# A change to a kernel

A Trainium2 kernel in raw Bass. Each change is traced through the code before it is run; then its result is given, and at the end why.

## The inputs

The reference program's inputs, by name, type and shape:

~~~text
L0_attn_x: float32 [16, 256, 128]
L0_attn_w_in: float32 [384, 128]
L0_attn_w_out: float32 [128, 128]
L0_ffn_gate_w: float32 [8, 128]
L0_ffn_wg: float32 [8, 128, 176]
L0_ffn_wu: float32 [8, 128, 176]
L0_ffn_wd: float32 [8, 176, 128]
L0_ffn_swg: float32 [128, 352]
L0_ffn_swu: float32 [128, 352]
L0_ffn_swd: float32 [352, 128]
L1_attn_Wq: float32 [128, 128]
L1_attn_bq: float32 [128]
L1_attn_Wk: float32 [128, 128]
L1_attn_bk: float32 [128]
L1_attn_Wv: float32 [128, 128]
L1_attn_bv: float32 [128]
L1_attn_Wo: float32 [128, 128]
L1_attn_bo: float32 [128]
L1_attn_rel_bias: float32 [16, 257]
L1_ffn_wqkv: float32 [2, 128, 1536]
L1_ffn_q_scale: float32 [2, 64]
L1_ffn_k_scale: float32 [2, 64]
L1_ffn_wo: float32 [2, 512, 128]
L1_ffn_ln_g: float32 [2, 128]
L1_ffn_ln_b: float32 [2, 128]
L1_ffn_w1: float32 [2, 128, 682]
L1_ffn_b1: float32 [2, 682]
L1_ffn_w2: float32 [2, 341, 128]
L1_ffn_b2: float32 [2, 128]
~~~

## The kernel

This version passes the check below. Parts that the changes do not touch are left out, as marked.

~~~python
import numpy as np
import concourse.bass as bass
from concourse import mybir
from contextlib import ExitStack
F32 = mybir.dt.float32
F32R = mybir.dt.float32r
BF16 = mybir.dt.bfloat16
I32 = mybir.dt.int32
ALU = mybir.AluOpType
ACT = mybir.ActivationFunctionType
AX = mybir.AxisListType
P = 128
NBATCH, SEQ = 16, 256
TPB = SEQ // P
NT = NBATCH * TPB
H, D = 16, 8
WIN = 64
NE, INTER, SHARED = 8, 176, 352
ROUTED = NE * INTER
FEAT = ROUTED + SHARED
FH, FD = 8, 64
INNER = FH * FD
HID = 341
DEPTH = 2
# ... lines 25 to 35 left out
def shape_constants():
# ... lines 37 to 40 left out
    bias = slopes[None, :, None] * delta[:, None, :].astype(np.float32)
    l0_table = np.where(valid[:, :, None, :], bias[:, None], MASKED).astype(np.float32)
    half = np.arange(0, FD, 2, dtype=np.float32)
# ... lines 44 to 66 left out
def build_kernel(nc, t, out):
    ctx = ExitStack()
    with ctx:
        X = ctx.enter_context(nc.sbuf_tensor("X", [P, NT, P], F32))
        Y = ctx.enter_context(nc.sbuf_tensor("Y", [P, NT, P], F32))
        S = ctx.enter_context(nc.sbuf_tensor("S", [P, NT, P], F32))
        ident = ctx.enter_context(nc.sbuf_tensor("ident", [P, P], F32))
        ps = ctx.enter_context(nc.psum_tensor("ps", [P, 8, 512], F32))
        skew = nc.dram_tensor("skew_scratch", (H, 512), F32, kind="Internal").ap()
        stats = ctx.enter_context(nc.sbuf_tensor("ln1_stats", [P, NT, 6], F32))
        with ExitStack() as early:
# ... lines 78 to 81 left out
            experts_loaded = early.enter_context(nc.semaphore("experts_loaded"))
            front(nc, t, ps, X, Y, ident, wgu, wd, sel, experts_loaded, skew, wparts)
            window_attention(nc, "a0", t, ps, ident, Y, S)
            experts(nc, t, ps, ident, X, Y, S, wparts, (wgu, wd, sel, experts_loaded), stats)
        weights = inner_weights(nc, ctx)
        with ExitStack() as late:
            table = late.enter_context(nc.sbuf_tensor("a1_table", [P, TPB, H, SEQ], F32))
            table_loaded = late.enter_context(nc.semaphore("a1_table_loaded"))
# ... lines 90 to 97 stand in the diff
        sp.dma_start(table[:, tile], src).then_inc(loaded, 16)
def inner_weights(nc, ctx):
    sb = lambda n, s: ctx.enter_context(nc.sbuf_tensor("i_" + n, s, F32))
    NC = len(chunks(HID))
    return {
        "A": sb("A", [P, 2, NC, 512]),
        "scales": sb("scales", [P, DEPTH, 2, FD]),
        "wo": sb("wo", [P, DEPTH, 4, P]),
        "w1": sb("w1", [P, DEPTH, 2 * HID]),
        "w2": sb("w2", [P, DEPTH, NC, P]),
        "b1": sb("b1", [P, DEPTH, 2, NC]),
        "vecs": sb("vecs", [P, DEPTH, 2]),
        "qkv_loaded": ctx.enter_context(nc.semaphore("i_qkv_loaded")),
        "w_loaded": ctx.enter_context(nc.semaphore("i_w_loaded")),
# ... lines 112 to 114 left out
def load_inner_weights(sp, t, weights):
    scales, wo, w1, w2, b1, vecs = (weights[n] for n in ("scales", "wo", "w1", "w2", "b1", "vecs"))
    def load(dst, src):
        sp.dma_start(dst, src, allow_slow_non_contiguous=True).then_inc(weights["w_loaded"], 16)
    for l in range(DEPTH):
        sp.dma_start(raw_projections(weights)[:, l, :], t["L1_ffn_wqkv"][l]).then_inc(weights["qkv_loaded"], 16)
    for l in range(DEPTH):
# ... lines 122 to 128 left out
        for j in range(2):
            at = j * HID
# ... lines 131 to 149 left out
    return nc.scalar.activation(rstd, rstd, ACT.Exp, scale=-0.5)
# ... lines 151 to 158 left out
def front(nc, t, ps, X, Y, ident, wgu, wd, sel, experts_loaded, skew, wparts):
# ... lines 160 to 162 left out
    with ExitStack() as c:
        sb = lambda n, s, d=F32: c.enter_context(nc.sbuf_tensor("r_" + n, s, d))
        sem = lambda n: c.enter_context(nc.semaphore("r_" + n))
# ... lines 166 to 168 left out
        mean, var, rstd, shift, tmp = (sb(n, [P, NT]) for n in ("mean", "var", "rstd", "shift", "tmp"))
# ... lines 170 to 180 left out
        (ident_loaded, gate_loaded, rel_loaded, rel_ext, rel_out, var_done, seeded, refined, own_rows, other_rows, gate_T, gate_sb, x_T, x_sb,
         logits, shifted, exped) = map(sem, (
            "ident_loaded", "gate_loaded", "rel_loaded", "rel_ext", "rel_out", "var_done", "seeded", "refined", "own_rows", "other_rows", "gate_T",
            "gate_sb", "x_T", "x_sb", "logits", "shifted", "exped"))
        x_loaded = [sem(f"x_loaded{q}") for q in range(4)]
        block = c.enter_context(nc.Block())
        @block.sync
        def _(sp):
            xv = t["L0_attn_x"].rearrange("b (t p) e -> p (b t) e", p=P)
            for q in range(4):
                sp.dma_start(X[:, QT * q:QT * (q + 1), :], xv[:, QT * q:QT * (q + 1), :]).then_inc(x_loaded[q], 16)
            sp.dma_start(ident[:, :], t["c_ident"]).then_inc(ident_loaded, 16)
            sp.dma_start(gw[:, :], t["L0_ffn_gate_w"]).then_inc(gate_loaded, 16)
            sp.dma_start(desc[:, :], t["c_descending"]).then_inc(gate_loaded, 16)
            sp.dma_start(rel[:, :], t["L1_attn_rel_bias"]).then_inc(rel_loaded, 16)
            for j, (w, sw) in enumerate((("wg", "swg"), ("wu", "swu"))):
                sp.dma_start(wgu[:, j, 0:ROUTED].rearrange("p (e i) -> p e i", e=NE),
                             t["L0_ffn_" + w].rearrange("e h i -> h e i")).then_inc(experts_loaded, 16)
                sp.dma_start(wgu[:, j, ROUTED:FEAT], t["L0_ffn_" + sw]).then_inc(experts_loaded, 16)
            wdf = t["L0_ffn_wd"].rearrange("e i h -> (e i) h")
            sp.dma_start(wd[:, 0:NR, :], wdf.rearrange("(c p) h -> p c h", p=P)).then_inc(experts_loaded, 16)
            sp.dma_start(wd[:, NR:NR + full, :],
                         t["L0_ffn_swd"][0:full * P, :].rearrange("(c p) h -> p c h", p=P)).then_inc(experts_loaded, 16)
            sp.dma_start(wd[0:SHARED - full * P, NR + full, :], t["L0_ffn_swd"][full * P:SHARED, :]).then_inc(experts_loaded, 16)
            sp.dma_start(sel[:, :], t["c_select"]).then_inc(experts_loaded, 16)
            sp.wait_ge(rel_ext, 3)
            sp.dma_start(skew, ext[:, :]).then_inc(rel_out, 16)
            sp.wait_ge(rel_out, 16)
        @block.gpsimd
        def _(pool):
            pool.wait_ge(rel_loaded, 16)
            nc.gpsimd.tensor_copy(ext[:, 127:384], rel[:, :]).then_inc(rel_ext, 1)
            nc.gpsimd.tensor_copy(ext[:, 0:127], rel[:, 0:1].broadcast_to([H, 127])).then_inc(rel_ext, 1)
            nc.gpsimd.tensor_copy(ext[:, 384:512], rel[:, 256:257].broadcast_to([H, 128])).then_inc(rel_ext, 1)
        @block.tensor
        def _(pe):
            def transpose(i):
                pe.wait_ge(own_rows, i + 1)
                pe.wait_ge(other_rows, i + 1)
                if i >= 2:
                    pe.wait_ge(x_sb, i - 1)
                for k in range(4):
                    last = nc.tensor.transpose(ps[:, i % 2, k * P:(k + 1) * P], Y[:, 4 * i + k, :], ident[:, :])
                last.then_inc(x_T, 1)
            def multiply(i):
                pe.wait_ge(x_sb, i + 1)
                for k in range(4):
                    at = (4 * i + k) * NE
                    last = nc.tensor.matmul(ps[:, 2, at:at + NE], xT[:, i % 2, k * P:(k + 1) * P], gwT[:, :], start=True, stop=True)
                last.then_inc(logits, 1)
            pe.wait_ge(ident_loaded, 16)
            pe.wait_ge(gate_loaded, 32)
            nc.tensor.transpose(ps[:, 3, 0:NE], gw[:, :], ident[0:NE, 0:NE]).then_inc(gate_T, 1)
            pe.wait_ge(gate_sb, 1)
            for i in range(ROUNDS):
                transpose(i)
                if i:
                    multiply(i - 1)
            multiply(ROUNDS - 1)
        @block.scalar
        def _(act):
            def other_row(i):
                n = 4 * i + 3
                nc.scalar.activation(Y[:, n, :], X[:, n, :], ACT.Identity, bias=shift[:, n:n + 1], scale=rstd[:, n:n + 1]).then_inc(other_rows, 1)
            def keep_transposed(i):
                act.wait_ge(x_T, i + 1)
                if i >= 2:
                    act.wait_ge(logits, i - 1)
                nc.scalar.activation(xT[:, i % 2, :], ps[:, i % 2, :], ACT.Copy).then_inc(x_sb, 1)
            start_ln_exp(nc, act)
            act.wait_ge(gate_T, 1)
            nc.scalar.activation(gwT[:, :], ps[:, 3, 0:NE], ACT.Copy).then_inc(gate_sb, 1)
            act.wait_ge(var_done, 1)
            inverse_deviations(nc, act, rstd[:, :], var[:, :]).then_inc(seeded, 1)
            act.wait_ge(refined, 1)
            other_row(0)
            for i in range(ROUNDS):
                if i + 1 < ROUNDS:
                    other_row(i + 1)
                keep_transposed(i)
            act.wait_ge(shifted, 1)
            nc.scalar.activation(lg[:], lg[:], ACT.Exp).then_inc(exped, 1)
# ... lines 263 to 328 left out
def normalise(nc, name, X, Y, stats, loads):
    with ExitStack() as c:
        mean, var, rstd, shift, tmp = (c.enter_context(nc.sbuf_tensor(f"{name}_{n}", [P, NT], F32)) for n in (
            "mean", "var", "rstd", "shift", "tmp"))
        var_done, seeded, refined = (c.enter_context(nc.semaphore(f"{name}_{n}")) for n in ("var_done", "seeded", "refined"))
        block = c.enter_context(nc.Block())
        @block.sync
        def _(sp):
            loads(sp)
        @block.scalar
        def _(act):
            start_ln_exp(nc, act)
            act.wait_ge(var_done, 1)
            inverse_deviations(nc, act, rstd[:, :], var[:, :]).then_inc(seeded, 1)
            act.wait_ge(refined, 1)
            for n in range(0, NT, 2):
                nc.scalar.activation(Y[:, n, :], X[:, n, :], ACT.Identity, bias=shift[:, n:n + 1], scale=rstd[:, n:n + 1])
            act.drain()
        @block.vector
        def _(dve):
            variances(nc, dve, stats, mean[:, :], var[:, :], tmp[:, :]).then_inc(var_done, 1)
            dve.wait_ge(seeded, 1)
            refined_deviations(nc, dve, rstd[:, :], var[:, :], mean[:, :], tmp[:, :], shift[:, :]).then_inc(refined, 1)
            for n in range(1, NT, 2):
                nc.vector.tensor_scalar(Y[:, n, :], X[:, n, :], mean[:, n:n + 1], rstd[:, n:n + 1], ALU.subtract, ALU.mult)
            dve.drain()
def window_attention(nc, name, t, ps, ident, Y, S):
# ... lines 356 to 358 left out
    U = TPB * NU
    UNITS = NBATCH * U
    TILES = NBATCH * TPB
    PAD = WIN
    SCALE = float(1.0 / np.sqrt(np.float32(D)))
    NVT = 2
    KT = 1
    AHEAD, NBUF = (4, 6)
    QG = 4
    XX = HG // 2
    with ExitStack() as c:
        sb = lambda n, s: c.enter_context(nc.sbuf_tensor(name + '_' + n, s, F32))
        sem = lambda n: c.enter_context(nc.semaphore(name + '_' + n))
# ... lines 372 to 388 left out
        block = c.enter_context(nc.Block())
# ... lines 390 to 392 left out
        AT = {'xy': -7, 'qk': -6, 'v': 0}
        FIRST = AT['xy']
        DELAY = 4
        LAST = (NBATCH + DELAY - 1) * U + AT['xy'] + 1
# ... lines 397 to 401 left out
        def unit(n):
            T, u = (n // NU, n % NU)
            half, pair = (u % 2, u // 2)
            return (T // TPB, T % TPB, pair, half)
        def head(n, b, xx):
            _, _, pair, half = unit(n)
            return QG * (2 * half + b) + XX * pair + xx
        def after(eng, signal, count):
            if count > 0:
                eng.wait_ge(signal, count)
        @block.sync
        def _(sp):
            wi = t['L0_attn_w_in'].rearrange('(c p) e -> p c e', p=P)
            sp.dma_start(wnat[:, 0:3, :], wi).then_inc(w_loaded, 16)
            sp.dma_start(wnat[:, 3, :], t['L0_attn_w_out']).then_inc(w_loaded, 16)
            sp.dma_start(own[:, :], t['c_quad']).then_inc(b_loaded, 16)
            sp.dma_start(table[:], t['c_l0_table']).then_inc(b_loaded, 16)
            sp.wait_ge(w_loaded, NWL)
            sp.wait_ge(b_loaded, NBL)
# ... lines 421 to 451 left out
        def _(pe):
# ... lines 453 to 458 left out
            def job(n, kind, i):
# ... lines 460 to 473 left out
                else:
                    for v in range(NVT):
                        for k in range(TPB):
                            at = PAD + P * k - WIN * v
                            last = nc.tensor.matmul(ps[:, 7, (v * TPB + k) * P:(v * TPB + k + 1) * P], xT[:, par, at:at + P], wT[:, 2, :], start=True, stop=True)
                last.then_inc(aux_ps, 1)
            def score(n):
# ... lines 481 to 485 left out
                for w in range(2):
                    for b in range(4):
                        g = 32 * b
                        at = WIN * (2 * tile + w)
# ... lines 490 to 498 left out
            def sums(m, part):
# ... lines 500 to 505 left out
                for xx in range(part * XX // 2, (part + 1) * XX // 2):
                    x = XX * pair + xx
                    first, final = (x == 0, x == QG - 1)
                    for k in range(KT):
                        for w in range(2):
                            for g in range(4):
                                src = probT[:, (2 * m + g // 2) % 4]
                                at = ((g % 2 * XX + xx) * KT + k) * P
# ... lines 514 to 516 left out
                        for g in range(4):
                            src = probT[:, (2 * m + g // 2) % 4]
                            at = ((g % 2 * XX + xx) * KT + k) * P
# ... lines 520 to 531 left out
        def _(act):
# ... lines 533 to 536 left out
            def job(n, kind, i):
                act.wait_ge(aux_ps, n + 1)
                par = i % 2
                if kind == 'xy':
                    if i < NBATCH:
                        last = nc.scalar.activation(xT[:, par, PAD:PAD + SEQ], ps[:, 7, 0:SEQ], ACT.Copy)
                    if i >= DELAY:
                        at = (i - DELAY) * TPB
# ... lines 545 to 573 left out
        def _(dve):
            dve.wait_ge(b_loaded, NBL)
            dve.wait_ge(zeroed, NZERO)
            def add_bias(n, slot):
                i, tile, pair, half = unit(n)
# ... lines 579 to 609 left out
def bias_attention(nc, name, t, ps, ident, Y, S, bias=None, loads=None):
# ... lines 611 to 613 left out
    U = TPB * NU
    UNITS = NBATCH * U
    TILES = NBATCH * TPB
    PAD = 0
    SCALE = float(1.0 / np.sqrt(np.float32(D)))
    NVT = 1
    KT = TPB
    AHEAD, NBUF = (4, 6)
    QG = 4
    XX = HG // 2
    with ExitStack() as c:
        sb = lambda n, s: c.enter_context(nc.sbuf_tensor(name + '_' + n, s, F32))
        sem = lambda n: c.enter_context(nc.semaphore(name + '_' + n))
# ... lines 627 to 646 left out
        block = c.enter_context(nc.Block())
# ... lines 648 to 650 left out
        AT = {'x': -7, 'qk': -6, 'v': -3}
        FIRST = AT['x']
        LAST = UNITS + 4
# ... lines 654 to 658 left out
        def unit(n):
            T, u = (n // NU, n % NU)
            half, pair = (u % 2, u // 2)
            return (T // TPB, T % TPB, pair, half)
        def head(n, b, xx):
            _, _, pair, half = unit(n)
            return QG * (2 * half + b) + XX * pair + xx
        def after(eng, signal, count):
            if count > 0:
                eng.wait_ge(signal, count)
        @block.sync
        def _(sp):
            for j, w in enumerate(('Wq', 'Wk', 'Wv', 'Wo')):
                sp.dma_start(wnat[:, j, :], t['L1_attn_' + w]).then_inc(w_loaded, 16)
            sp.dma_start(own[:, :], t['c_quad']).then_inc(b_loaded, 16)
            for j, b in enumerate(('bq', 'bk')):
                sp.dma_start(bqk[:, j:j + 1], t['L1_attn_' + b].unsqueeze(1), allow_slow_non_contiguous=True).then_inc(b_loaded, 16)
            for j, b in enumerate(('bv', 'bo')):
                sp.dma_start(bvo[:, j, :], t['L1_attn_' + b].unsqueeze(0).broadcast_to([P, P])).then_inc(b_loaded, 16)
            sp.wait_ge(w_loaded, NWL)
            sp.wait_ge(b_loaded, NBL)
            if loads:
                loads(sp)
        @block.gpsimd
        def _(pool):
            nc.gpsimd.memset(V[:], 0.0).then_inc(zeroed, 1)
            nc.gpsimd.memset(ones[:], 0.0)
            pool.drain()
            for x in range(QG):
                nc.gpsimd.memset(ones[:, x, 0:D], 1.0).then_inc(zeroed, 1)
            pool.wait_ge(b_loaded, NBL)
            pool.wait_ge(zeroed, NZERO)
            def mask_keys(i):
                pool.wait_ge(k_sb, i + 1)
                nc.gpsimd.tensor_tensor(kM[:, i % 2, :, PAD:PAD + SEQ], kT[:, :].unsqueeze(1).broadcast_to([P, QG, SEQ]), own[:, :].unsqueeze(2).broadcast_to([P, QG, SEQ]), ALU.mult).then_inc(masked, 1)
            def shift(n):
                slot = n % NBUF
                pool.wait_ge(max_done, n + 1)
                s = prob[:, slot]
                nc.gpsimd.tensor_tensor(s, s, top[:, slot].unsqueeze(2).broadcast_to([P, HG, KW]), ALU.subtract).then_inc(shifted, 1)
            mask_keys(0)
            for n in range(UNITS):
                i, r = divmod(n + 4, U)
                if r == 0 and 1 <= i < NBATCH:
                    mask_keys(i)
                shift(n)
        @block.tensor
        def _(pe):
# ... lines 707 to 712 left out
            def job(n, kind, i, tile):
# ... lines 714 to 718 left out
                elif kind == 'qk':
                    rows = [xT[:, par, PAD:PAD + SEQ], xR[:, par, :]]
                    for j in range(2):
                        last = nc.tensor.matmul(ps[:, 7, j * SEQ:(j + 1) * SEQ], wT[:, j, :], rows[j], start=True, stop=True)
                elif kind == 'v':
                    for v in range(NVT):
                        for k in range(TPB):
                            at = PAD + P * k - WIN * v
                            rows = xR[:, par, at:at + P]
# ... lines 728 to 751 left out
            def sums(m, part):
# ... lines 753 to 758 left out
                for xx in range(part * XX // 2, (part + 1) * XX // 2):
                    x = XX * pair + xx
                    first, final = (x == 0, x == QG - 1)
                    for k in range(KT):
                        for w in range(1):
                            for g in range(4):
                                src = probT[:, (2 * m + g // 2) % 4]
                                at = ((g % 2 * XX + xx) * KT + k) * P
# ... lines 767 to 769 left out
                        for g in range(4):
                            src = probT[:, (2 * m + g // 2) % 4]
                            at = ((g % 2 * XX + xx) * KT + k) * P
# ... lines 773 to 825 left out
        def _(dve):
# ... lines 827 to 830 left out
            def add_bias(n, slot):
                i, tile, pair, half = unit(n)
# ... lines 833 to 871 left out
def experts(nc, t, ps, ident, X, Y, S, wparts, weights, stats):
    CH = chunks(FEAT)
    NC, NR = len(CH), ROUTED // P
    N = 512
# ... lines 876 to 878 left out
    with ExitStack() as c:
        sb = lambda n, s, d=F32: c.enter_context(nc.sbuf_tensor("e_" + n, s, d))
        sem = lambda n: c.enter_context(nc.semaphore("e_" + n))
# ... lines 882 to 897 left out
        block = c.enter_context(nc.Block())
# ... lines 899 to 908 left out
        def after(eng, signal, count):
            if not isinstance(count, int) or count > 0:
                eng.wait_ge(signal, count)
        @block.sync
        def _(sp):
            def stage(i):
                sp.dma_start(xs[:], Y[:, bass.ds(i * 4, 4), :]).then_inc(staged, 16)
                sp.dma_start(ws[:, :, 0:3 * NE], wparts[:, bass.ds(i * 4, 4), :]).then_inc(staged, 16)
            sp.wait_ge(cleared, 2)
            stage(0)
            with sp.Fori(1, ROUNDS) as i:
                sp.wait_ge(x_T, i)
                sp.wait_ge(w_T, i)
                stage(i)
            sp.wait_ge(staged, 32 * ROUNDS)
# ... lines 924 to 981 left out
        def _(act):
# ... lines 983 to 996 left out
            def part(i, parity):
                for s in range(NC + 1):
                    if s < NC and exists(i):
# ... lines 1000 to 1002 left out
                        nc.scalar.activation(sg[0:n, s % 2, :], ps[0:n, s % 2, :], ACT.Silu).then_inc(gate_sb, 1)
                    if s == 0 and exists(i - 1):
                        act.wait_ge(down, i * NC)
                        after(act, out_T, i - 1)
                        nc.scalar.activation(gT[:, :], ps[:, 7, :], ACT.Silu).then_inc(out_sb, 1)
# ... lines 1008 to 1024 left out
        def _(pool):
            nc.gpsimd.memset(ws[:], 0.0).then_inc(cleared, 1)
            nc.gpsimd.memset(sel16[:], 0.0).then_inc(cleared, 1)
            def part(i, parity):
                if exists(i):
                    for b in range(NC):
                        n = CH[b][1]
                        pool.wait_ge(h_hi, i * NC + b + 1)
                        nc.gpsimd.tensor_tensor(hh[0:n, b % HBUF, 1, :], h[0:n, b % HBUF, :],
                                                hh[0:n, b % HBUF, 0, :].bitcast(F32), ALU.subtract).then_inc(h_lo, 1)
            rounds(pool, part)
        @block.vector
        def _(dve):
# ... lines 1038 to 1041 left out
            def part(i, parity):
                for s in range(NC):
                    if exists(i):
# ... lines 1045 to 1049 left out
                        nc.vector.tensor_tensor(hs, ps[0:n, 2 + s % 2, :], sg[0:n, s % 2, :], ALU.mult).then_inc(h1, 1)
                        if s < NR:
                            dve.drain()
                            dve.wait_ge(route_ps, i * NR + s + 1)
                            nc.vector.tensor_tensor(hs, ps[0:n, 4 + s % 2, :], hs, ALU.mult).then_inc(h2, 1)
                    if s == 2 and exists(i - 1):
# ... lines 1056 to 1059 left out
                        nc.vector.tensor_tensor(X[:, bass.ds(i * 4 - 4, 4), :], X[:, bass.ds(i * 4 - 4, 4), :], upd[:],
                                                ALU.add).then_inc(x_new, 1)
# ... lines 1062 to 1070 left out
            dve.wait_ge(w_hi, 2)
            nc.vector.tensor_tensor(wd_lo[:, 0:NC - 1, :], wd[:, 0:NC - 1, :], wd_hi[:, 0:NC - 1, :].bitcast(F32),
                                    ALU.subtract).then_inc(w_lo, 1)
            rest = CH[-1][1]
# ... lines 1075 to 1081 stand in the diff
    TT = DEPTH * TILES
    QUADS = TT // 4
    LEAD = 5
    CH = chunks(HID)
    NC = len(CH)
# ... lines 1087 to 1090 left out
    QBUF = 5
    KBUF = 3
    RING = 8
    with ExitStack() as c:
        sb = lambda n, s: c.enter_context(nc.sbuf_tensor("i_" + n, s, F32))
        sem = lambda n: c.enter_context(nc.semaphore("i_" + n))
# ... lines 1097 to 1104 left out
        qk = sb("qk", [P, QBUF, 2, FH, FD])
# ... lines 1106 to 1117 left out
        ms = sb("ms", [P, 4, P])
        st = sb("st", [P, 4, 6])
        mv = sb("mv", [P, 4, 2])
        var = sb("var", [P, 4])
        rstd = sb("rstd", [P, 4])
        mtmp = sb("mtmp", [P, 4])
        mT = sb("mT", [P, N])
        G = sb("G", [P, NC, N])
        A, scales, wo, w1, w2, b1, vecs, qkv_loaded, w_loaded = (weights[n] for n in (
            "A", "scales", "wo", "w1", "w2", "b1", "vecs", "qkv_loaded", "w_loaded"))
        mn = G[:, 0, :].rearrange("p (k e) -> p k e", k=4)
        rotary = prob[:].rearrange("p b h k -> p (b h k)")[:, 0:TPB * 4 * FD].rearrange("p (t j d) -> p t j d", t=TPB, j=4)
        wqkv = raw_projections(weights)
        (once, hi_done, lo_done, ones_set, zeroed, tables, x_T, x_sb, qk_ps, sq_sb, qk_sb, sin_done, ss_done, clipped, rn_seed, rn_done,
         cos_done, rotated, qk_done, v_ps, v_sb, qk_T, qkT_sb, scores, masked, max_done, exped,
         p_T, pT_sb, pv, o_sb, o_T, oT_sb, y_ps, y_att, m_staged, m_var, m_seed, m_norm, m_T, m_sb, ga_ps, g_sb,
         a_sb, gelu_sb, hm_done, z_ps, y_mlp) = map(sem, (
            "once", "hi_done", "lo_done", "ones_set", "zeroed", "tables", "x_T", "x_sb", "qk_ps", "sq_sb", "qk_sb", "sin_done", "ss_done",
            "clipped", "rn_seed", "rn_done", "cos_done", "rotated", "qk_done", "v_ps", "v_sb",
# ... lines 1137 to 1146 stand in the diff
        def layer(T):
            return T // TILES
        def is_tile(T):
            return 0 <= T < TT
        def round_at(step, ahead):
            R, c = divmod(step - ahead, 4)
            return (R, c) if 0 <= R < QUADS else (None, c)
        def after(eng, signal, count):
            if count > 0:
                eng.wait_ge(signal, count)
        def y_tile(T):
            return T % TILES
        def projections_taken(eng, step):
            after(eng, sin_done, max(0, min(step + LEAD + 1, TT)))
        def banks_01_free(eng, step):
            projections_taken(eng, step - 1)
            R, c = round_at(step - 1, 8)
            if R is not None and c < NC:
                eng.wait_ge(g_sb, R * NC + c + 1)
                eng.wait_ge(a_sb, R * NC + c + 1)
        def bank_3_free(eng, step):
# ... lines 1168 to 1170 left out
            if R is not None and c < 2:
                eng.wait_ge(y_mlp, 2 * R + c + 1)
        @block.sync
        def _(sp):
# ... lines 1175 to 1185 left out
            def stage(R):
                sp.wait_ge(y_att, 4 * R + 4)
                after(sp, m_norm, R)
                at = y_tile(4 * R)
                sp.dma_start(ms[:, :, 0:HALF], Y[:, at:at + 4, 0:HALF]).then_inc(m_staged, 16)
                sp.dma_start(ms[1:P, :, HALF:P], Y[0:P - 1, at:at + 4, HALF:P]).then_inc(m_staged, 16)
                for k in range(2):
                    sp.dma_start(ms[0:1, 2 * k + 1, HALF:P], Y[P - 1:P, at + 2 * k, HALF:P]).then_inc(m_staged, 16)
            for step in range(FIRST, LAST):
                R, c = round_at(step, 5)
                if R is not None and c == 0:
# ... lines 1197 to 1202 stand in the diff
                    sp.wait_ge(v_next[slot // TPB], 16 * TT // VBUF)
            sp.wait_ge(m_staged, 64 * QUADS)
            sp.wait_ge(w_loaded, 16 * NLOAD)
            sp.wait_ge(once, 32)
            sp.wait_ge(qkv_loaded, 16 * DEPTH)
        @block.gpsimd
        def _(pool):
# ... lines 1210 to 1216 left out
            nc.gpsimd.memset(ms[:], 0.0).then_inc(zeroed, 1)
            def ones_row():
                pool.wait_ge(lo_done, DEPTH)
                nc.gpsimd.memset(A[:, :, 2, :], 1.0).then_inc(ones_set, 1)
            def rotate(T):
                s = qk[:, T % QBUF]
                cosines = rot[:, layer(T), T % TPB, 0::2, :].unsqueeze(2).broadcast_to([P, 2, FH, FD])
                pool.wait_ge(tables, layer(T) + 1)
                pool.wait_ge(qk_sb, T + 1)
                after(pool, qk_T, T - QBUF + 1)
                nc.gpsimd.tensor_tensor(s, raw[:, T % 2], cosines, ALU.mult).then_inc(cos_done, 1)
                pool.wait_ge(sin_done, T + 1)
                pool.drain()
                nc.gpsimd.tensor_tensor(s, s, rt[:], ALU.add).then_inc(rotated, 1)
# ... lines 1231 to 1233 left out
            def normalise(T):
# ... lines 1235 to 1237 left out
                nc.gpsimd.tensor_tensor(flat, flat, rn[:, T // TPB % 2, T % TPB].unsqueeze(2).broadcast_to([P, 2 * FH, FD]),
                                        ALU.mult).then_inc(qk_done, 1)
            def gate(R):
                pool.wait_ge(gelu_sb, R + 1)
                pool.wait_ge(a_sb, (R + 1) * NC)
                w = CH[2][1]
                nc.gpsimd.tensor_tensor(A[:, R % 2, 0:2], A[:, R % 2, 0:2], G[:, 0:2], ALU.mult)
                nc.gpsimd.tensor_tensor(A[0:w, R % 2, 2], A[0:w, R % 2, 2], G[0:w, 2], ALU.mult).then_inc(hm_done, 1)
            for step in range(FIRST, LAST):
                if is_tile(step + 2):
                    normalise(step + 2)
                e, odd = divmod(step + LEAD - 1, TPB)
                if odd and is_tile(step + LEAD - 1):
                    clip(e)
                R, c = round_at(step, 11)
                if R is not None and c == 0:
                    gate(R)
                if is_tile(step + LEAD):
# ... lines 1256 to 1261 stand in the diff
            def tokens(T):
                if T >= TILES:
                    pe.wait_ge(y_mlp, (T - TILES) // 2 + 1)
                nc.tensor.transpose(ps[:, 3, P:2 * P], Y[:, y_tile(T), :], ident[:, :]).then_inc(x_T, 1)
            def here(half, T):
                return half[:, P * (T % RING):P * (T % RING + 1)]
            def project_qk(T):
                l = layer(T)
# ... lines 1270 to 1284 left out
            def transpose_qk(T):
# ... lines 1286 to 1292 left out
                last.then_inc(qk_T, 1)
# ... lines 1294 to 1333 left out
            def transpose_out(T):
                pe.wait_ge(o_sb, T + 1)
                flat = o[:].rearrange("p h d -> p (h d)")
                for u in range(4):
                    last = nc.tensor.transpose(ps[:, 6, u * P:(u + 1) * P], flat[:, u * P:(u + 1) * P], ident[:, :])
                last.then_inc(o_T, 1)
            def project_out(T):
                pe.wait_ge(oT_sb, T + 1)
                for u in range(4):
                    last = nc.tensor.matmul(ps[:, 3, 0:P], oT[:, u, :], wo[:, layer(T), u, :], start=(u == 0), stop=(u == 3))
# ... lines 1344 to 1366 stand in the diff
                if is_tile(step):
                    after(pe, v_sb, step + 1)
                    bank_3_free(pe, step)
                    score(step)
                if is_tile(step + LEAD):
                    banks_01_free(pe, step)
                    project_qk(step + LEAD)
# ... lines 1374 to 1392 left out
                if R is not None and c == 0:
# ... lines 1394 to 1396 left out
                    mlp_tokens(R)
# ... lines 1398 to 1401 left out
                R, c = round_at(step, 8)
                if R is not None and c < NC:
                    projections_taken(pe, step)
# ... lines 1405 to 1410 stand in the diff
                act.add_instruction(mybir.InstLoadActFuncSet(act_func_set_id=LN_EXP_SET, name=nc.get_next_instruction_name(),
                                                             ins=[], outs=[]))
            load_ln_exp()
            act.wait_ge(qkv_loaded, 16 * DEPTH)
            for l in range(DEPTH):
# ... lines 1416 to 1440 left out
            def keep_qkT(T):
                k = T % KBUF
                act.wait_ge(zeroed, KZERO)
                act.wait_ge(qk_T, T + 1)
# ... lines 1445 to 1461 left out
            def inverse_deviation(R):
                act.wait_ge(m_var, R + 1)
                nc.scalar.activation(rstd[:], var[:], ACT.Ln)
                act.drain()
                nc.scalar.activation(rstd[:], rstd[:], ACT.Exp, scale=-0.5).then_inc(m_seed, 1)
            def keep_gate(R, c):
                w = CH[c][1]
# ... lines 1469 to 1480 stand in the diff
                    gelu(R)
                if is_tile(step + LEAD):
                    keep_qk(step + LEAD)
# ... lines 1484 to 1494 left out
                if is_tile(step + LEAD):
                    squares(step + LEAD)
                e, odd = divmod(step + LEAD - 1, TPB)
                if odd and is_tile(step + LEAD - 1):
                    inverse_norm(e)
                if is_tile(step + 2):
                    keep_qkT(step + 2)
# ... lines 1502 to 1507 stand in the diff
                dve.wait_ge(qkv_loaded, 16 * DEPTH)
                dve.wait_ge(hi_done, l + 1)
                nc.vector.tensor_tensor(w_lo[:, l, :], wqkv[:, l, :], w_hi[:, l, :].bitcast(F32), ALU.subtract).then_inc(lo_done, 1)
# ... lines 1511 to 1521 left out
            def refine(r, v, tmp, done):
# ... lines 1523 to 1526 left out
                nc.vector.scalar_tensor_tensor(r, tmp, 1.5, r, ALU.add, ALU.mult).then_inc(done, 1)
            def add_mask(T):
# ... lines 1529 to 1531 left out
                nc.vector.tensor_tensor(prob[:, T % 2], ps[:, 2:4, :].rearrange("p b (a k) -> p (b a) k", k=KW), mb,
                                        ALU.add).then_inc(masked, 1)
                dve.drain()
                nc.vector.tensor_reduce(top[:, T % 2], prob[:, T % 2], AX.X, ALU.max, negate=True).then_inc(max_done, 1)
# ... lines 1536 to 1544 left out
            def square_sums(T):
# ... lines 1546 to 1548 left out
                nc.vector.tensor_reduce(ss[:, e % 2, k], sq[:].rearrange("p j h d -> p (j h) d"), AX.X, ALU.add).then_inc(ss_done, 1)
# ... lines 1550 to 1552 left out
            def quotient(T):
# ... lines 1554 to 1558 left out
                nc.vector.tensor_tensor(o[:].rearrange("p (b h) d -> p b h d", b=2), sums[:, :, :, 0:FD],
                                        rden[:].unsqueeze(3).broadcast_to([P, 2, 4, FD]), ALU.mult).then_inc(o_sb, 1)
# ... lines 1561 to 1572 left out
            def bank_3_written(step):
                R, c = round_at(step, 12)
                if is_tile(step + LEAD + 1):
                    dve.wait_ge(x_T, step + LEAD + 2)
# ... lines 1577 to 1580 left out
            def add_out(T):
                dve.wait_ge(y_ps, T + 1)
                dst = Y[:, y_tile(T), :]
                nc.vector.tensor_tensor(dst, ps[:, 3, 0:P], dst, ALU.add).then_inc(y_att, 1)
            def moments(R):
                dve.wait_ge(m_staged, 64 * (R + 1))
                for k in range(4):
                    nc.vector.bn_stats(st[:, k, :], ms[:, k, :])
                dve.drain()
                for k in range(4):
                    nc.vector.bn_aggr(mv[:, k, :], st[:, k, :])
                dve.drain()
# ... lines 1593 to 1599 stand in the diff
                dve.drain()
# ... lines 1601 to 1607 stand in the diff
                l = layer(4 * R)
                dve.wait_ge(m_T, R + 1)
                after(dve, ga_ps, R * NC)
                nc.vector.tensor_scalar(mT[:, :], ps[:, 0, :], vecs[:, l, 0:1], vecs[:, l, 1:2], ALU.mult, ALU.add).then_inc(m_sb, 1)
            def keep_value(R, c):
                w = CH[c][1]
# ... lines 1614 to 1625 stand in the diff
                if not odd and is_tile(step + 2):
                    norms(e)
                if step == FIRST + 1:
                    rotation_table(0)
                    dve.drain()
                if step == FIRST + 4:
# ... lines 1632 to 1653 left out
                if R is not None and c == 0:
                    deviations(R)
                R, c = round_at(step, 8)
                if R is not None and c < NC:
                    keep_value(R, c)
                R, c = round_at(step, 6)
# ... lines 1660 to 1695 stand in the diff
        "L1_ffn_q_scale", "L1_ffn_k_scale", "L1_ffn_wo", "L1_ffn_ln_g", "L1_ffn_ln_b", "L1_ffn_w1", "L1_ffn_b1",
        "L1_ffn_w2", "L1_ffn_b2"]
def kernel(**inputs):
    import numpy as _np
# ... lines 1700 to 1713 left out
~~~

## The check

Each version is built for the chip and then run in the instruction-level simulator with its race detector on. The run must end, and the outputs must be finite and agree with the reference within bounds. A version can fail by a data race, a semaphore race, a deadlock, NaN or inf, wrong values, a read of memory that it has not written, or a refusal by the build. The simulator fills memory that was never written with NaN and refuses most reads of bytes that still belong to an earlier tile.

## Change 1, to the kernel above

~~~diff
--- before.py
+++ after.py
@@ -90,8 +90,7 @@
             normalise(nc, "ln1", X, Y, stats, lambda sp: load_bias_table(sp, skew, table, table_loaded))
             bias_attention(nc, "a1", t, ps, ident, Y, S, (table, table_loaded),
                            lambda sp: load_inner_weights(sp, t, weights))
-        inner_layers(nc, t, ps, ident, Y, weights)
-        finish(nc, X, Y, S, out)
+        inner_layers(nc, t, ps, ident, X, Y, S, out, weights)
 def load_bias_table(sp, skew, table, loaded):
     for tile in range(TPB):
         src = bass.AP(tensor=skew.tensor, offset=skew.offset + P * tile, ap=[[1, P], [512, H], [1, SEQ]])
@@ -1075,7 +1074,7 @@
             nc.vector.tensor_tensor(wd_lo[0:rest, NC - 1, :], wd[0:rest, NC - 1, :],
                                     wd_hi[0:rest, NC - 1, :].bitcast(F32), ALU.subtract).then_inc(w_lo, 1)
             rounds(dve, part)
-def inner_layers(nc, t, ps, ident, Y, weights):
+def inner_layers(nc, t, ps, ident, X, Y, S, out, weights):
     KW = 2 * WIN
     N = 512
     TILES = NBATCH * TPB
@@ -1137,10 +1136,17 @@
             "qk_T", "qkT_sb", "scores", "masked", "max_done", "exped", "p_T", "pT_sb", "pv", "o_sb", "o_T",
             "oT_sb", "y_ps", "y_att", "m_staged", "m_var", "m_seed", "m_norm", "m_T", "m_sb", "ga_ps", "g_sb", "a_sb",
             "gelu_sb", "hm_done", "z_ps", "y_mlp"))
+        silu_done, total, last_gelu, last_gated, last_silu, last_total, stored = map(sem, (
+            "silu_done", "total", "last_gelu", "last_gated", "last_silu", "last_total", "stored"))
+        last_mn = qk[:, 0, 0].rearrange("p h d -> p (h d)").rearrange("p (k e) -> p k e", k=4)
+        last_G = [qk[:, 1 + c, 0].rearrange("p h d -> p (h d)") for c in range(NC)]
+        CHUNK_BANKS = ((4, 5), (6, 7), (0, 1))
+        ov = out.rearrange("b (t p) e -> p (b t) e", p=P)
         v_own = [sem(f"v_own{slot}") for slot in range(VBUF)]
         v_next = [sem(f"v_next{slot}") for slot in range(VBUF // TPB)]
         block = c.enter_context(nc.Block())
-        FIRST, LAST = -(LEAD + 1), TT + 10
+        FIRST, LAST = -(LEAD + 1), TT + 3
+        FINAL, FIRST_FINAL = QUADS - 1, QUADS // 2
         NLOAD = DEPTH * (1 + 1 + 3 + 4 + 2 + 2)
         HZERO, KZERO, VZERO = 2, 3, 3 + VBUF
         NZERO = VZERO + 1
@@ -1197,6 +1203,14 @@
                     stage(R)
                 if is_tile(step + 1):
                     window_values(step + 1)
+            for q in range(FINAL - FIRST_FINAL):
+                sp.wait_ge(total, q + 1)
+                sp.dma_start(ov[:, 4 * q:4 * q + 4, :], X[:, 4 * q:4 * q + 4, :]).then_inc(stored, 16)
+            for half in range(2):
+                at = y_tile(4 * FINAL) + 2 * half
+                sp.wait_ge(last_total, half + 1)
+                sp.dma_start(ov[:, at:at + 2, :], X[:, at:at + 2, :]).then_inc(stored, 16)
+            sp.wait_ge(stored, 16 * (FINAL - FIRST_FINAL + 2))
             for slot in range(VBUF):
                 sp.wait_ge(v_own[slot], 16 * TT // VBUF)
                 if slot % TPB == 0:
@@ -1256,6 +1270,13 @@
                     rotate(step + LEAD)
                 if step == 0:
                     ones_row()
+            gate(FINAL - 1)
+            for q in range(FINAL - FIRST_FINAL):
+                rows = slice(4 * q, 4 * q + 4)
+                pool.wait_ge(silu_done, q + 1)
+                nc.gpsimd.tensor_tensor(Y[:, rows, :], Y[:, rows, :], S[:, rows, :], ALU.mult)
+                pool.drain()
+                nc.gpsimd.tensor_tensor(X[:, rows, :], X[:, rows, :], Y[:, rows, :], ALU.add).then_inc(total, 1)
         @block.tensor
         def _(pe):
             pe.wait_ge(w_loaded, 16 * NLOAD)
@@ -1344,23 +1365,31 @@
                 last.then_inc(y_ps, 1)
             def mlp_tokens(R):
                 pe.wait_ge(m_norm, R + 1)
+                rows = last_mn if R == FINAL else mn
                 for k in range(4):
-                    last = nc.tensor.transpose(ps[:, 0, k * P:(k + 1) * P], mn[:, k, :], ident[:, :])
+                    last = nc.tensor.transpose(ps[:, 0, k * P:(k + 1) * P], rows[:, k, :], ident[:, :])
                 last.then_inc(m_T, 1)
             def mlp_chunk(R, c):
                 a, w = CH[c]
+                banks = CHUNK_BANKS[c] if R == FINAL else (0, 1)
                 pe.wait_ge(m_sb, R + 1)
                 for j in range(2):
                     at = (1 - j) * HID + a
-                    last = nc.tensor.matmul(ps[0:w, j, :], w1[:, layer(4 * R), at:at + w], mT[:, :], start=True, stop=True)
+                    last = nc.tensor.matmul(ps[0:w, banks[j], :], w1[:, layer(4 * R), at:at + w], mT[:, :], start=True, stop=True)
                 last.then_inc(ga_ps, 1)
             def mlp_out(R, half):
-                pe.wait_ge(hm_done, R + 1)
+                if R == FINAL:
+                    pe.wait_ge(last_gated, NC)
+                else:
+                    pe.wait_ge(hm_done, R + 1)
+                bank = 3 - half if R >= FINAL - 1 else 3
+                if R == FINAL:
+                    pe.wait_ge(y_mlp, 2 * R + half - 1)
                 for k in range(2):
                     for c in range(NC):
                         w = CH[c][1] + (c == NC - 1)
                         at = P * (2 * half + k)
-                        last = nc.tensor.matmul(ps[:, 3, (2 + k) * P:(3 + k) * P], A[0:w, R % 2, c, at:at + P], w2[0:w, layer(4 * R), c, :],
+                        last = nc.tensor.matmul(ps[:, bank, (2 + k) * P:(3 + k) * P], A[0:w, R % 2, c, at:at + P], w2[0:w, layer(4 * R), c, :],
                                                 start=(c == 0), stop=(c == NC - 1))
                 last.then_inc(z_ps, 1)
             for step in range(FIRST, LAST):
@@ -1405,6 +1434,15 @@
                     if not is_tile(step + LEAD):
                         banks_01_free(pe, step)
                     mlp_chunk(R, c)
+            pe.wait_ge(g_sb, FINAL * NC)
+            pe.wait_ge(a_sb, FINAL * NC)
+            mlp_tokens(FINAL)
+            for c in range(NC):
+                mlp_chunk(FINAL, c)
+            pe.wait_ge(y_mlp, 2 * (FINAL - 1))
+            for R in (FINAL - 1, FINAL):
+                for half in range(2):
+                    mlp_out(R, half)
         @block.scalar
         def _(act):
             def load_ln_exp():
@@ -1469,12 +1507,13 @@
                 act.wait_ge(ga_ps, R * NC + c + 1)
                 after(act, hm_done, R)
                 nc.scalar.activation(G[0:w, c, :], ps[0:w, 0, :], ACT.Identity, bias=b1[0:w, layer(4 * R), 1, c:c + 1]).then_inc(g_sb, 1)
-            def gelu(R):
+            def gelu(R, back=True):
                 w = CH[2][1]
                 act.drain()
                 nc.scalar.activation(G[:, 0:2, :], G[:, 0:2, :], ACT.Gelu)
                 nc.scalar.activation(G[0:w, 2, :], G[0:w, 2, :], ACT.Gelu).then_inc(gelu_sb, 1)
-                load_ln_exp()
+                if back:
+                    load_ln_exp()
             for step in range(FIRST, LAST):
                 R, c = round_at(step, 11)
                 if R is not None and c == 0:
@@ -1502,6 +1541,28 @@
                 R, c = round_at(step, 8)
                 if R is not None and c < NC:
                     keep_gate(R, c)
+            inverse_deviation(FINAL)
+            gelu(FINAL - 1, False)
+            nc.scalar.preload_act_table(ACT.Silu)
+            for R in range(FIRST_FINAL, FINAL - 1):
+                at = y_tile(4 * R)
+                act.wait_ge(y_mlp, 2 * R + 2)
+                nc.scalar.activation(Y[:, at:at + 4, :], Y[:, at:at + 4, :], ACT.Silu).then_inc(silu_done, 1)
+            nc.scalar.preload_act_table(ACT.Gelu)
+            act.wait_ge(qk_T, TT)
+            for c in range(NC):
+                w = CH[c][1]
+                act.wait_ge(ga_ps, FINAL * NC + c + 1)
+                nc.scalar.activation(last_G[c][0:w], ps[0:w, CHUNK_BANKS[c][0], :], ACT.Gelu,
+                                     bias=b1[0:w, DEPTH - 1, 1, c:c + 1]).then_inc(last_gelu, 1)
+            nc.scalar.preload_act_table(ACT.Silu)
+            at = y_tile(4 * (FINAL - 1))
+            act.wait_ge(y_mlp, 2 * FINAL)
+            nc.scalar.activation(Y[:, at:at + 4, :], Y[:, at:at + 4, :], ACT.Silu).then_inc(silu_done, 1)
+            for half in range(2):
+                at = y_tile(4 * FINAL) + 2 * half
+                act.wait_ge(y_mlp, 2 * FINAL + half + 1)
+                nc.scalar.activation(Y[:, at:at + 2, :], Y[:, at:at + 2, :], ACT.Silu).then_inc(last_silu, 1)
         @block.vector
         def _(dve):
             def low_weights(l):
@@ -1593,7 +1654,11 @@
                 nc.vector.tensor_scalar(var[:], mv[:, :, 1], 1e-5, None, ALU.add).then_inc(m_var, 1)
             def deviations(R):
                 dve.wait_ge(m_seed, R + 1)
-                after(dve, hm_done, R)
+                if R == FINAL:
+                    dve.wait_ge(qk_T, TT)
+                else:
+                    after(dve, hm_done, R)
+                rows = last_mn if R == FINAL else mn
                 nc.vector.scalar_tensor_tensor(mtmp[:], var[:], -0.5, rstd[:], ALU.mult, ALU.mult)
                 dve.drain()
                 nc.vector.tensor_tensor(mtmp[:], mtmp[:], rstd[:], ALU.mult)
@@ -1601,7 +1666,7 @@
                 nc.vector.scalar_tensor_tensor(rstd[:], mtmp[:], 1.5, rstd[:], ALU.add, ALU.mult)
                 dve.drain()
                 for k in range(4):
-                    last = nc.vector.tensor_scalar(mn[:, k, :], ms[:, k, :], mv[:, k, 0:1], rstd[:, k:k + 1],
+                    last = nc.vector.tensor_scalar(rows[:, k, :], ms[:, k, :], mv[:, k, 0:1], rstd[:, k:k + 1],
                                                    ALU.subtract, ALU.mult)
                 last.then_inc(m_norm, 1)
             def keep_mlp_tokens(R):
@@ -1614,12 +1679,14 @@
                 dve.wait_ge(ones_set, 1)
                 dve.wait_ge(ga_ps, R * NC + c + 1)
                 after(dve, z_ps, 2 * (R - 1))
-                nc.vector.tensor_scalar(A[0:w, R % 2, c, :], ps[0:w, 1, :], b1[0:w, layer(4 * R), 0, c:c + 1], None,
+                bank = CHUNK_BANKS[c][1] if R == FINAL else 1
+                nc.vector.tensor_scalar(A[0:w, R % 2, c, :], ps[0:w, bank, :], b1[0:w, layer(4 * R), 0, c:c + 1], None,
                                         ALU.add).then_inc(a_sb, 1)
             def add_mlp(R, half):
                 dve.wait_ge(z_ps, 2 * R + half + 1)
                 at = y_tile(4 * R) + 2 * half
-                nc.vector.tensor_tensor(Y[:, at:at + 2, :], ps[:, 3, 2 * P:4 * P].rearrange("p (k e) -> p k e", k=2), Y[:, at:at + 2, :],
+                bank = 3 - half if R >= FINAL - 1 else 3
+                nc.vector.tensor_tensor(Y[:, at:at + 2, :], ps[:, bank, 2 * P:4 * P].rearrange("p (k e) -> p k e", k=2), Y[:, at:at + 2, :],
                                         ALU.add).then_inc(y_mlp, 1)
             for step in range(FIRST, LAST):
                 e, odd = divmod(step + 2, TPB)
@@ -1660,36 +1727,24 @@
                 if R is not None and c == 0:
                     moments(R)
                 dve.drain()
-def finish(nc, X, Y, S, out):
-    Q = NT // 4
-    ov = out.rearrange("b (t p) e -> p (b t) e", p=P)
-    with ExitStack() as c:
-        sem = lambda n: c.enter_context(nc.semaphore("f_" + n))
-        gated, product, total, stored = map(sem, ("gated", "product", "total", "stored"))
-        block = c.enter_context(nc.Block())
-        @block.scalar
-        def _(act):
-            for q in range(4):
-                nc.scalar.activation(Y[:, q * Q:(q + 1) * Q, :], Y[:, q * Q:(q + 1) * Q, :], ACT.Silu).then_inc(gated, 1)
-        @block.gpsimd
-        def _(pool):
-            for q in range(4):
-                pool.wait_ge(gated, q + 1)
-                s = slice(q * Q, (q + 1) * Q)
-                nc.gpsimd.tensor_tensor(Y[:, s, :], Y[:, s, :], S[:, s, :], ALU.mult).then_inc(product, 1)
-        @block.vector
-        def _(dve):
-            for q in range(4):
-                dve.wait_ge(product, q + 1)
-                s = slice(q * Q, (q + 1) * Q)
-                nc.vector.tensor_tensor(X[:, s, :], Y[:, s, :], X[:, s, :], ALU.add).then_inc(total, 1)
-        @block.sync
-        def _(sp):
-            for q in range(4):
-                sp.wait_ge(total, q + 1)
-                s = slice(q * Q, (q + 1) * Q)
-                sp.dma_start(ov[:, s, :], X[:, s, :]).then_inc(stored, 16)
-            sp.wait_ge(stored, 64)
+            deviations(FINAL)
+            keep_mlp_tokens(FINAL)
+            for c in range(NC):
+                keep_value(FINAL, c)
+            for half in range(2):
+                add_mlp(FINAL - 1, half)
+            for c in range(NC):
+                w = CH[c][1]
+                dve.wait_ge(last_gelu, c + 1)
+                nc.vector.tensor_tensor(A[0:w, FINAL % 2, c, :], A[0:w, FINAL % 2, c, :], last_G[c][0:w], ALU.mult).then_inc(last_gated, 1)
+            for half in range(2):
+                add_mlp(FINAL, half)
+            for half in range(2):
+                at = y_tile(4 * FINAL) + 2 * half
+                dve.wait_ge(last_silu, half + 1)
+                nc.vector.tensor_tensor(Y[:, at:at + 2, :], Y[:, at:at + 2, :], S[:, at:at + 2, :], ALU.mult)
+                dve.drain()
+                nc.vector.tensor_tensor(X[:, at:at + 2, :], X[:, at:at + 2, :], Y[:, at:at + 2, :], ALU.add).then_inc(last_total, 1)
 _INS = ["L0_attn_x", "L0_attn_w_in", "L0_attn_w_out", "L0_ffn_gate_w", "L0_ffn_wg", "L0_ffn_wu", "L0_ffn_wd",
         "L0_ffn_swg", "L0_ffn_swu", "L0_ffn_swd", "L1_attn_Wq", "L1_attn_bq", "L1_attn_Wk", "L1_attn_bk",
         "L1_attn_Wv", "L1_attn_bv", "L1_attn_Wo", "L1_attn_bo", "L1_attn_rel_bias", "L1_ffn_wqkv",
~~~

### Trace

1. Hunks in order.
- Top level: `inner_layers` now takes X, S, out; `finish` is no longer called.
- Setup: seven semaphores; `last_mn` aliases qk slot 0, `last_G` aliases qk slots 1..3; `CHUNK_BANKS`; `LAST` falls from 74 to 67 (TT = 64); FINAL = 15, FIRST_FINAL = 8.
- SP: nine stores of X to `ov` on `stored`.
- Pool: `gate(14)`, then Y*S and X+Y for quads 0..6.
- PE: last round's PSUM banks, `mlp_out` banks 3/2, a tail after the loop.
- ACT: tail with Silu, per-chunk Gelu, table preloads.
- DVE: `deviations`, `keep_value`, `add_mlp` operands; a tail that replaces the gate and part of `finish`.

2. Loop cut. Does step 66 still reach everything that has no tail copy? `moments` uses `round_at(step, 6)`: R=15, c=0 is step 66, kept. `stage(15)` is step 65, kept. `mlp_chunk`, `keep_gate` and `keep_value` use 8: R=14 runs at 64, 65, 66, kept. Gelu and gate use 11: R=14 would be step 67, and both tails call them. The old end at step 73 matches `round_at(step, 12)` for R=15, c=1, so R=13 output is at 64 and 65, and R=14 is left to the tail. Attention's last delays are in omitted lines; `stage(15)` needs y_att 64, and printed lines cannot contradict that. Counts close on what is printed.

3. qk aliases. Slots are [P, 8, 64] per half, 512 fp32, matching `(k e)` with k=4 and a chunk of N=512. `deviations(15)` runs `dve.wait_ge(qk_T, TT)` and ACT runs `act.wait_ge(qk_T, TT)` before writing. `last.then_inc(qk_T, 1)` occurs once per tile, so 64 means the last transpose has read qk; Pool's writes precede it through qk_done. Slots 0 and 1..3 are disjoint. Closed.

4. PSUM in the last round. PE waits g_sb 45 and a_sb 45, so banks 0 and 1 are read out for R=14. `mlp_tokens(15)` writes bank 0 after m_norm 16; DVE copies it to mT and gives m_sb 16. Chunk 0 uses banks 4, 5, chunk 1 uses 6, 7, chunk 2 uses 0, 1. Could an attention reader still be in banks 4..7? m_norm 16 follows m_staged, which follows y_att 64, after the last out-projection has consumed oT_sb; the consumers of the earlier attention banks lie upstream of it. ACT reads 4, 6, 0 and DVE reads 5, 7, 1, which are separate banks and agree with j=0 as gate and j=1 as value.

5. `mlp_out`. PE waits y_mlp 28. R=14 writes bank 3 (z_ps 29) and bank 2 (z_ps 30). R=15 half 0 waits last_gated 3 and y_mlp 29, reuses bank 3; half 1 waits y_mlp 30, reuses bank 2. Each reuse follows the DVE read of that bank. The groups in one bank are sequential, so `start=(c == 0)` clears no open group (the Trainium skill's PSUM page: a first matmul clears bits over the whole bank, not data).

6. Cycle search. ACT: m_var 16, gelu(14), Silu for R=8..13 on y_mlp 18..28 (all from the DVE loop), Gelu on ga_ps 46..48, Silu on y_mlp 30, then 31 and 32. DVE: m_seed 16, m_T 16, ga_ps 46..48, z_ps 29 and 30, last_gelu 1..3, z_ps 31 and 32, last_silu 1..2. PE's `hm_done` 15 comes from Pool's gate, which needs gelu_sb 15 and a_sb 45. Each wait is fed by earlier work. No deadlock.

7. Final arithmetic. silu_done reaches 6 + 1 = 7; Pool runs q = 0..6 over rows 0..27, with `pool.drain()` between product and sum. DVE handles 28..31 with `dve.drain()`. Stores: 7 + 2 = 9, and the wait is 16 * 9 = 144. Silu on rows 28..29 may overlap `add_mlp(15, 1)` on rows 30..31; they are disjoint. Stage DMAs that read Y finish before `moments`, hence before y_mlp. Closed.

8. ACT tables. Inverse deviation runs before `gelu(14, False)`, with the Ln/Exp set reloaded by round 13. `preload_act_table` has no printed use elsewhere; nothing printed rules it out.

9. A in the last round. `keep_value(15, c)` writes `A[0:w, 1, c, :]` on DVE. WAR: `after(dve, z_ps, 28)` covers PE's R=13 read. Then, on the same DVE, `nc.vector.tensor_tensor(A[0:w, FINAL % 2, c, :], A[0:w, FINAL % 2, c, :], last_G[c][0:w], ALU.mult)` reads and rewrites those bytes. What orders that read after the write's completion? In other rounds the multiply is on Pool after `pool.wait_ge(a_sb, (R + 1) * NC)`. The tail has no a_sb 48 wait and no `dve.drain()` from the writes to the multiply; the drains in `deviations` come before the writes.

10. Indirect order for step 9. The last_gelu wait: ACT waited ga_ps, qk_T and y_mlp at most 28, none raised after `keep_value(15, 0)`. The z_ps 29 and 30 waits: PE had m_sb 16, a_sb 45, hm_done 15, y_mlp 28, again nothing later. DVE never waits on y_mlp. So only queue order stands between them. The VectorE page of the Trainium skill says the pipeline flush is not a data-visibility fence and that a same-engine read after write needs a semaphore; it also measures that one intervening DVE op removes the stale read, and two `add_mlp` ops intervene. Real data would thus probably be right. The passing code drains or waits at each printed same-engine dependency on DVE: after `masked`, after `h1` even with a wait following, and at each loop step's end.

11. Weighing. Banks, counts, aliases, waits and final stores close. The exposed place is the in-place multiply on A, ordered by DVE queue position alone. A detector that requires completion order would report it as a data race; one that credits in-order execution across intervening instructions would let it through. A race on A is the likelier outcome, with a pass the main alternative.

Verdict before the run: it fails with a data race (chance of passing: 42 in 100).

### Result

The version failed with a data race.

~~~text
RaceCondition: Single-core race (core 0)
READ(i_A) without proper synchronization with prior op WRITE(i_A) which is DVE instruction #2196, but this READ is only synchronized with DVE instructions through #2195.
Prior Instruction I-26008 : DVE TensorScalarPtr wait:S[i_z_ps]>=28 out=[dt.float32@i_A_set+1536:[[3072, 128], [1, 512]]] in=[dt.float32@ps_set+2560:[[4096, 128], [1, 512]], dt.float32@i_b1_set+6:[[12, 128], [1, 1]]] op0=AluOpType.add reverse0=False op1=AluOpType.bypass reverse1=False apply_transpose=False is_tensor_scalar_addr=False is_scalar_tensor_tensor=False is_tensor_tensor_scan=False negate_second_output=False  update:S[i_a_sb]++1
Current Instruction I-26022 : DVE TensorTensor wait:S[i_last_gelu]>=1 out=[dt.float32@i_A_set+1536:[[3072, 128], [1, 512]]] in=[dt.float32@i_A_set+1536:[[3072, 128], [1, 512]], dt.float32@i_qk_set+1024:[[5120, 128], [1, 512]]] op=AluOpType.mult  update:S[i_last_gated]++1
~~~

## Trying a fix

Steps 9 to 11 found it. DVE #2196, I-26008, is `keep_value(FINAL, 0)` (bank 5, `i_A_set+1536`); I-26022 is the tail's multiply, synchronized only through #2195. One `dve.drain()` before the multiply loop must complete all three writes; `last_gelu` cannot.

~~~diff
--- before.py
+++ after.py
@@ -1734,4 +1734,5 @@
             for half in range(2):
                 add_mlp(FINAL - 1, half)
+            dve.drain()
             for c in range(NC):
                 w = CH[c][1]
~~~

The drain follows `keep_value(FINAL, c)` for all three chunks and precedes every multiply on `A`, so each read follows a completed write. It changes no semaphore count and waits only for earlier DVE work, whose z_ps inputs do not need `last_gated`; no cycle appears. The other printed tail dependencies have drains or semaphore chains. The remaining risk is a second fault behind this one, in left-out readers of qk or banks 4 to 7, or in the activation tables. Chance of passing: 82 in 100.

The patched version passed the check.

The run confirms that the reported race is gone and that no second fault shows in the simulator; the patched version was not run on a chip. The patch cures the fault. Where it stands, the drain also orders the two `add_mlp(FINAL - 1, half)` calls before the first multiply, which the reported race does not need. By the code, a drain straight after the `keep_value` loop, or a DVE wait for `a_sb` 48, would be another place; neither was run.

## Why change 1 failed

Queue order does not make a same-engine read after write on DVE safe: the reader needs a drain or a semaphore wait that implies the write's completion. The rule comes from the message and from the Trainium skill's VectorE page. Before the change the multiply was on Pool, protected by `pool.wait_ge(a_sb, (R + 1) * NC)`. That page also measured one intervening DVE op removing the stale read, so whether a chip would read stale data here is unclear.

The trace in hindsight. Steps 9 and 10 decided it: the in-place multiply on A, then no indirect edge from `a_sb`. Both hold when recounted.

The drains that the trace names, after `masked`, after `h1` and at each loop step's end, are all printed.

Step 2 leaned on left-out lines, as did step 3's link through `qk_done`, whose wait on PE is not printed, and step 4's account of attention readers, and step 8 left `preload_act_table` open. The patched version keeps all of these and passes, which settles them for the simulator only. Step 11 left the detector's rule as a guess; the message settles it.

To carry over. When a multiply moves from another engine onto the one that writes its operand, check that the semaphore wait lost with the move is replaced by a drain or wait, since intervening instructions on that queue do not satisfy the race check.
